# A change to a kernel

A Trainium2 kernel in raw Bass. Each change is traced through the code before it is run; then its result is given, and at the end why.

## The inputs

The reference program's inputs, by name, type and shape:

~~~text
x: float32 [4, 512, 512]
fside_BxSxS_0: float32 [4, 512, 512]
cond_512: float32 [4, 128]
L0_cond_w: float32 [512]
L0_cond_u: float32 [512]
L0_attn_Wq: float32 [512, 512]
L0_attn_Wk: float32 [512, 512]
L0_attn_Wv: float32 [512, 512]
L0_attn_Wg: float32 [512, 512]
L0_attn_Wo: float32 [512, 512]
L0_attn_gamma: float32 [512]
L0_attn_beta: float32 [512]
L0_cond2_w: float32 [512]
L0_cond2_u: float32 [512]
L0_ffn_gate_weight: float32 [16, 512]
L0_ffn_e_score_correction_bias: float32 [16]
L0_ffn_gate_proj: float32 [16, 352, 512]
L0_ffn_up_proj: float32 [16, 352, 512]
L0_ffn_down_proj: float32 [16, 512, 352]
L0_ffn_shared_gate_w: float32 [704, 512]
L0_ffn_shared_up_w: float32 [704, 512]
L0_ffn_shared_down_w: float32 [512, 704]
L1_cond_w: float32 [512]
L1_cond_u: float32 [512]
L1_attn_W_in: float32 [2192, 512]
L1_attn_W_theta: float32 [32, 512]
L1_attn_W_lambda: float32 [16, 512]
L1_attn_W_out: float32 [512, 1024]
L1_attn_B_bias: float32 [1, 64]
L1_attn_C_bias: float32 [1, 64]
L1_attn_A_log: float32 [16]
L1_attn_D_param: float32 [16]
L1_attn_dt_bias: float32 [16]
L1_cond2_w: float32 [512]
L1_cond2_u: float32 [512]
L1_ffn_gate_w: float32 [2048, 512]
L1_ffn_up_w: float32 [2048, 512]
L1_ffn_down_w: float32 [512, 2048]
~~~

## The kernel

This version passes the check below. Parts that the changes do not touch are left out, as marked.

~~~python
from contextlib import ExitStack
import concourse.bass as bass
from concourse import mybir
import numpy as np
F32 = mybir.dt.float32
F32R = mybir.dt.float32r
BF16 = mybir.dt.bfloat16
U32 = mybir.dt.uint32
ALU = mybir.AluOpType
ACT = mybir.ActivationFunctionType
AX = mybir.AxisListType
P = 128
NB, T, D = 4, 512, 512
NC = D // P
NT = T // P
# ... lines 16 to 23 left out
TOPK = 6
SLOTS, HALF = 256, 128
NWH = NB * T * TOPK // SLOTS
NHF = (NB * T * TOPK + NE * (HALF - 1)) // HALF - 2 * NWH
NTL = NWH + NHF
# ... lines 29 to 32 left out
SH, SP_, SN = 16, 64, 64
# ... lines 34 to 42 left out
    def __init__(self, sem, per, unit=1, before=0):
        self.sem, self.per, self.unit, self.before = sem, per, unit, before
    def at(self, b, k):
        return (b * self.per + k + self.before) * self.unit
# ... lines 47 to 59 left out
        row, at, size = np.arange(P), np.arange(P // 2), 1 << i
# ... lines 61 to 85 left out
    at, n = {}, 0
    for k, v in parts.items():
        at[k] = (n, v.shape[1])
# ... lines 89 to 101 left out
def build(nc, A, out, scratch_fq, scratch_mx):
# ... lines 103 to 113 left out
    with ctx:
# ... lines 115 to 118 left out
        def series(name, steps, once=False):
            sem = ctx.enter_context(nc.semaphore(name))
            return [Event(sem, 0 if once else steps, 1, i) for i in range(steps)]
        banks = [ctx.enter_context(nc.psum_tensor(f"bank{i}", [P, 512], F32)) for i in range(8)]
        def bank(i, rows=P):
            return banks[i][0:rows, :]
        passed = ctx.enter_context(nc.semaphore("passed"))
        def hold(eng):
            eng.sem_inc(passed, 1)
        const = sb("const", ctab.shape[1])
        def cst(name, rows=P):
            a, n = cat[name]
            return const[0:rows, a:a + n]
        eps_ln, eps_rms, one = (const[:, cat["eps"][0] + i:cat["eps"][0] + i + 1] for i in range(3))
        xT = sb("xT", NC * T)
        hT = sb("hT", NC * T)
# ... lines 135 to 157 left out
        csl = carve(NT * SH)
        eL = carve(NT * SH)
        ecs = carve(NT * SH)
        dend = carve(NT * SH)
        ncs = carve(NT * SH)
# ... lines 163 to 169 left out
        NTK = NT * TOPK
        at0 = pos[0] - NB * NT - 8 - 2 * NB * NTK - NC - 4 - 5 * NT * SH
        sel_slot = small[:, at0:at0 + NB * NTK]
        sel_e = small[:, at0 + 96:at0 + 96 + NB * NTK]
        base = small[:, at0 + 192:at0 + 192 + NE]
        slot_u = [small[:, at0 + 208 + i * NTK:at0 + 208 + (i + 1) * NTK].bitcast(U) for i in range(2)]
# ... lines 176 to 178 left out
        def w(a, n, parts=P):
            assert a + n <= WCOLS, (a, n)
            return work[0:parts, a:a + n]
        RCOLS = 12288
        parts = sb("parts", RCOLS)
        big = parts[:, :]
# ... lines 185 to 191 left out
        setup_pe, wo_beta = series("setup_pe", 2, once=True)
        setup_act, wo_scaled = series("setup_act", 2, once=True)
# ... lines 194 to 196 left out
        r_half, r_scan, r_done = series("r_dve", 3)
        r_ek, r_eu, r_eu2 = series("r_act", 3)
# ... lines 199 to 204 left out
        x2_ready = ev("x2_ready", NT)
        sig2 = ev("sig2", NT)
        h2_ready = ev("h2_ready", NT)
# ... lines 208 to 238 left out
        ln_mean, ln_var, m_logit, m_pref = series("row_pe", 4)
        ln_sd, m_score = series("row_act", 2)
        *h1_ready, m_mask, m_slot = series("row_dve", NC + 2)
# ... lines 242 to 253 left out
        ids_put = [ev(f"ids_put{i}", NTK, 16) for i in range(2)]
        relaid = ev("relaid", 0, 16)
        e_tab, e_phys, *e_pad = series("e_tab", 5, once=True)
# ... lines 257 to 269 left out
        e_y = ev("e_y", 2)
# ... lines 271 to 273 left out
        y_acc = ev("y_acc", NB * NTK)
        y_sum = ev("y_sum", NT)
        y_tr = ev("y_tr", NT)
        ld_xb = ev("ld_xb", 1, 16)
        ld_r2 = ev("ld_r2", 1, 16)
        ld_r3 = ev("ld_r3", 1, 16)
        ld_sm = ev("ld_sm", 1, 16)
        ld_sw = ev("ld_sw", 4, 16)
        ld_so = ev("ld_so", 2, 16)
        s_proj, s_ms, s_dtavg, s_perm, s_tm, s_cb = series("s_set_pe", 6)
        s_raw, s_sq, s_th, s_ln, s_rms, s_ea, s_sin, s_exps = series("s_set_act", 8)
        s_v, s_dt, s_cs, s_ang, s_bcn, s_rope, s_tmc, s_cst = series("s_set_dve", 8)
        s_xz = ev("s_xz", NT * 4)
        s_silu = ev("s_silu", NT * 4)
        s_shift = ev("s_shift", NT)
        s_xg = ev("s_xg", NT)
        s_csb = ev("s_csb", NT * 4)
        s_exp = ev("s_exp", NT * 4)
        s_free = ev("s_free", NT)
        s_m = ev("s_m", NT * 4)
        s_yd = ev("s_yd", NT)
# ... lines 295 to 322 left out
        def ch(ap, c):
            return ap[:, c * T:(c + 1) * T]
        def r3(ap, n):
            return ap.rearrange("p (a n) -> p a n", n=n)
        def tile_of(x, k):
            return x[:, 0:NC * T].rearrange("p (c t) -> p c t", c=NC)[:, :, k * P:(k + 1) * P]
# ... lines 329 to 331 left out
        tot, at = [], 0
# ... lines 333 to 337 left out
        Am = [w(6144, 2048), big[:, 0:2048]]
# ... lines 339 to 351 left out
        shw = [big[:, 2048 + j * (GUW + DW):2048 + (j + 1) * (GUW + DW)] for j in range(ST)]
# ... lines 353 to 357 left out
        fch = [big[:, 11264 + s * T:11264 + (s + 1) * T] for s in range(2)]
        LEVEL_PIECES = [{i: 6 + 4 * c + n for n, i in enumerate((0, 1, 4, 5))} for c in range(NC - 1)] + [{3: 18, 4: 19}]
# ... lines 360 to 377 left out
        hg = [r3(big[:, a:a + 2 * D], D) for a in (768, 9408)]
        yo = [w(14848 + s * 1024, 1024) for s in range(2)]
        xt = [r3(xT[:, s * 1024:(s + 1) * 1024], SLOTS) for s in range(2)]
        einter = [hT[:, s * 768:(s + 1) * 768] for s in range(2)]
        esg = big[:, 0:768]
# ... lines 383 to 386 left out
        pin = [big[:, PQ + s * 512:PQ + (s + 1) * 512] for s in range(NIN)]
        pq = [big[:, PQ + 2048 + s * 512:PQ + 2560 + s * 512] for s in range(2)]
        pt_ = [big[:, PQ + 3072 + s * 512:PQ + 3584 + s * 512] for s in range(2)]
        pv = [big[:, PQ + 4096 + s * 512:PQ + 4608 + s * 512] for s in range(NQV)]
        pm = [big[:, PQ + 5632 + s * 512:PQ + 6144 + s * 512] for s in range(NQV)]
        pamx = [big[:, PQ + 7168 + s * 64:PQ + 7232 + s * 64] for s in range(NQV)]
        NFQ, NMX = 26, 48
        NPREP = NFQ + NMX
# ... lines 395 to 401 stand in the diff
        wm6 = w(14912, 1024).rearrange("p (c o) -> p c o", c=NC)
        ynT = w(0, 8 * T)
        ynT8 = ynT.rearrange("p (i t) -> p i t", i=8)
        xh = [w(4096 + k * 1024, 1024) for k in range(NT)]
        o = 8192
        Xd = w(o, 1024)
# ... lines 408 to 411 left out
        state = w(o + 4096, 1024, SN)
        tm = w(13312, NT * 3 * SH).rearrange("p (k a h) -> p k a h", k=NT, a=3)
        Btm = w(13504, NT * SN).rearrange("p (k n) -> p k n", k=NT)
        Gm = w(13760, NT * P).rearrange("p (k n) -> p k n", k=NT)
        Dx = w(16320, 1024)
        BCn = small2[0:SN, 0:2 * T].rearrange("p (a t) -> p a t", a=2)
# ... lines 418 to 423 left out
        bsq = w(o, 2 * T, SN).rearrange("p (a t) -> p a t", a=2)
        brs = w(14912, 2 * T, SN).rearrange("p (a t) -> p a t", a=2)
        th = w(o + 1024, T, SN)
        ang = w(o + 1536, T, SN)
        trg = w(o + 2048, 2 * T, SN).rearrange("p (a t) -> p a t", a=2)
        nrd = w(o + 3072, 2 * T, SN).rearrange("p (a t) -> p a t", a=2)
# ... lines 430 to 435 left out
        fw = [big[:, s * 6144:(s + 1) * 6144].rearrange("p (m c o) -> p m c o", m=3, c=4) for s in range(2)]
# ... lines 437 to 450 left out
        LAST = NTL - 3
# ... lines 452 to 463 left out
        def _(sp):
            for dst, src in ((const[:, :], A["consts"]), (condT, A["condT"]),
                             (wu, A["wu"]), (gwT, A["gwT"]),
                             (gate_bias, A["gate_bias"].rearrange("(a n) -> a n", a=1).to_broadcast([P, NE])),
                             (bcb, A["bc_bias"]), (alog, A["A_log"].rearrange("(a n) -> a n", n=1)),
                             (dtb, A["dt_bias"].rearrange("(a n) -> a n", n=1)),
                             (Dbc, A["D_param"].rearrange("(a n) -> a n", a=1).to_broadcast([P, SH]))):
# ... lines 471 to 504 left out
            def store_r(m):
                b, _, c = unit_of(m)
                sp.wait_ge(r_done.sem, r_done.at(m, 1))
                for g in range(2):
                    sp.dma_start(d_r[b, g][:, c, :], ch(R[g], c)).then_inc(st_r[m % 2].sem, 16)
# ... lines 510 to 542 left out
            def first_tiles():
                sp.wait_ge(e_tab.sem, e_tab.at(0, 1))
                for i in range(2):
                    sp.wait_ge(ids_put[i].sem, ids_put[i].at(1, NTK))
# ... lines 547 to 575 left out
            def load_batch(b):
                sp.dma_start(r3(xb[:, :], T), d_x[b]).then_inc(ld_xb.sem, 16)
# ... lines 578 to 585 left out
            for j in range(NTL):
# ... lines 587 to 603 left out
                if j == NTL - 2:
# ... lines 605 to 610 left out
                    for m in (2, 3, 1):
                        sp.dma_start(wzx[:, m, :, :], scratch_fq[m]).then_inc(ld_sw.sem, 16)
                for jj in ([j - 1] if j else []) + ([j] if j == NTL - 1 else []):
                    sp.wait_ge(e_y.sem, e_y.at(jj, 2))
# ... lines 615 to 617 left out
            sp.dma_start(wm6, scratch_fq[6][:, :, 0:256]).then_inc(ld_sm.sem, 16)
            for b in range(NB):
                for m in (2, 0, 1, 3) if b else (0,):
# ... lines 621 to 624 left out
                    sp.dma_start(wzx[:, m, :, :], scratch_fq[m]).then_inc(ld_sw.sem, 16)
                if b == 0:
                    sp.wait_ge(y_sum.sem, y_sum.at(0, NT))
                for m in range(2):
                    sp.dma_start(wout[:, m, :, :], scratch_fq[4 + m]).then_inc(ld_so.sem, 16)
                if b:
                    load_r3(b)
                    sp.wait_ge(x4_ready.sem, x4_ready.at(b - 1, NC))
                    sp.dma_start(out[b - 1], r3(X2[(b - 1) % 2][:, :], T)).then_inc(stored.sem, 16)
                for ib in range(FB):
                    s = ib % 2
                    if ib == 0:
                        sp.wait_ge(s_xz.sem, s_xz.at(b, NT * 4))
# ... lines 638 to 642 left out
                    if ib == 1 and b + 1 < NB:
                        load_batch(b + 1)
                        sp.dma_start(wm6, scratch_fq[6][:, :, 0:256]).then_inc(ld_sm.sem, 16)
            for oc in range(NC):
                sp.wait_ge(x4_ready.sem, x4_ready.at(NB - 1, oc + 1))
                sp.dma_start(out[NB - 1][:, oc, :], ch(X2[(NB - 1) % 2], oc)).then_inc(stored.sem, 16)
            sp.wait_ge(stored.sem, 16 * (NB - 1 + NC))
        @block.tensor
        def _(pe):
            pe.wait_ge(ld_const.sem, 16 * 9)
            idn = cst("ident")
            pe.matmul(bank(0)[:, 0:NB], cst("ones"), condT, start=True, stop=True).then_inc(setup_pe.sem, 1)
# ... lines 655 to 764 left out
            def attention_out(b):
                pe.wait_ge(y_evac.sem, y_evac.at(b * NC + NC - 1, 1))
                pe.matmul(bank(0), cst("avg_d"), ch(yT, NC - 1), start=False, stop=True).then_inc(ln_mean.sem, 1)
# ... lines 768 to 781 left out
            def route_and_share(b):
# ... lines 783 to 805 left out
                for j in range(ST):
# ... lines 807 to 814 left out
                    if j == (0 if b == NB - 1 else 1):
                        pe.wait_ge(m_mask.sem, m_mask.at(b, 1))
                        pe.matmul(bank(7)[:, 64:128], cst("tri"), rk[:, 448:512], start=True, stop=True)
                        pe.matmul(bank(7)[:, 128:192], cst("ones"), rk[:, 448:512], start=True, stop=True)\
# ... lines 819 to 822 left out
            for b in range(NB):
# ... lines 824 to 828 left out
                for k in range(NC):
                    if k == NC - 1:
                        pe.wait_ge(h0_ready.sem, h0_ready.at(b, 2))
                    for m in PIECES[:2]:
                        mm = pe.matmul(bank(PB0[m]), gw[:, m, k, :], ch(hT, k), start=(k == 0), stop=(k == NC - 1))
# ... lines 834 to 845 left out
            def expert_x(j):
# ... lines 847 to 849 left out
                for s in subs(j):
                    if j:
                        pe.wait_ge(e_xt.sem, e_xt.at(j - 1, s + 1))
                    for c in range(NC):
                        mm = pe.transpose(bank(XB[s])[:, c * P:(c + 1) * P], hg[j % 2][:, s, c * P:(c + 1) * P], idn)
# ... lines 855 to 865 left out
            def half_turn(j):
                pe.wait_ge(e_int.sem, j + 1)
                for m in range(EC):
                    n = min(P, EI - m * P)
                    mm = pe.transpose(bank(XB[1])[0:n, m * P:(m + 1) * P], erow(j)[:, m * P:m * P + n], idn)
                mm.then_inc(e_row.sem, 1)
            def expert_down(j):
# ... lines 873 to 877 left out
                for s in subs(j):
                    if j:
                        pe.wait_ge(e_y.sem, e_y.at(j - 1, s + 1))
# ... lines 881 to 886 left out
            def prep_transpose(i):
# ... lines 888 to 890 left out
                for c in range(4):
                    mm = pe.transpose(bank(QB_)[:, c * P:(c + 1) * P], pq[i % 2][:, c * P:(c + 1) * P], idn)
# ... lines 893 to 896 left out
            for j in range(NTL):
# ... lines 898 to 919 left out
                if j + 1 < NTL:
# ... lines 921 to 924 left out
                    expert_down(j - 1)
                for i in prep_tiles(j - 1)[1:]:
                    prep_transpose(i)
            expert_down(NTL - 1)
            def combine(b, k):
                pe.wait_ge(y_sum.sem, y_sum.at(b, k + 1))
# ... lines 931 to 958 stand in the diff
                            mm = pe.matmul(bank(3 + q, SN), cst("avg_n", SN), bsq[:, q, :], start=True, stop=True)
# ... lines 960 to 972 stand in the diff
                            tk = slice(kk * P, (kk + 1) * P)
                            for a, src in enumerate((gmt, bet, cst_)):
                                pe.transpose(bank(2)[:, (kk * 3 + a) * SH:(kk * 3 + a + 1) * SH], src[:, tk],
                                             idn[0:SH, 0:SH])
                            pe.transpose(bank(3)[:, kk * SN:(kk + 1) * SN], BCn[:, 0, tk], idn[0:SN, 0:SN])
                        pe.matmul(bank(4)[:, 0:NT * SH], cst("ones", SH), dl, start=True, stop=True)\
                          .then_inc(s_tm.sem, 1)
                        for kk in range(NT):
                            tk = slice(kk * P, (kk + 1) * P)
                            mm = pe.matmul(bank(5)[:, tk], BCn[:, 0, tk], BCn[:, 1, tk], start=True, stop=True)
                        mm.then_inc(s_cb.sem, 1)
                    if i >= 2:
                        pe.wait_ge(s_silu.sem, s_silu.at(b, i - 1))
                    for kk in range(NC):
                        mm = pe.matmul(bank(6 + i % 2), ch(hT, kk)[:, k * P:(k + 1) * P], wzx[:, m, kk, :],
                                       start=(kk == 0), stop=(kk == NC - 1))
                    mm.then_inc(s_xz.sem, 1)
                pe.wait_ge(s_silu.sem, s_silu.at(b, NT * 4))
                pe.wait_ge(s_cst.sem, s_cst.at(b, 1))
                def x_transpose(t, dst=7):
                    pe.wait_ge(h_tile.sem, h_tile.at(b, t + 1))
                    if t == 2:
                        pe.wait_ge(x3_ready.sem, x3_ready.at(b, NT))
                    if t == 3:
                        pe.wait_ge(f_vx.sem, f_vx.at(b, t))
                    for c in range(NC):
                        mm = pe.transpose(bank(dst)[:, c * P:(c + 1) * P], ch(hT, c)[:, t * P:(t + 1) * P], idn)
                    mm.then_inc(f_tx.sem, 1)
                def xq_transpose(t):
# ... lines 1002 to 1006 left out
                    for c in range(NC):
                        mm = pe.transpose(bank(6)[:, c * P:(c + 1) * P], fqx[t % 2][:, c * P:(c + 1) * P], idn)
# ... lines 1009 to 1021 left out
                def y_transposes(k):
                    pe.wait_ge(s_yn.sem, s_yn.at(b, k + 1))
                    for i in range(8):
                        mm = pe.transpose(bank(2 + i // 4)[:, (i % 4) * P:(i % 4 + 1) * P],
                                          Yt[k % 2][:, i * P:(i + 1) * P], idn)
                    mm.then_inc(s_tr.sem, 1)
                def out_project(k, half):
# ... lines 1029 to 1034 left out
                    for oc in range(2 * half, 2 * half + 2):
                        for i in range(8):
                            mm = pe.matmul(bank(7)[:, oc * P:(oc + 1) * P], wout[:, i // 4, i % 4, oc * P:(oc + 1) * P],
                                           ynT8[:, i, k * P:(k + 1) * P], start=(i == 0), stop=(i == 7))
                    if half:
                        mm.then_inc(s_out.sem, 1)
                for k in range(NT):
# ... lines 1042 to 1044 left out
                    for h in range(2):
                        col = slice(h * 512, (h + 1) * 512)
                        mm = pe.matmul(bank(h), cst("shift"), xh[k][:, col], start=True, stop=(k == 0))
                        if k:
                            mm = pe.matmul(bank(h), cst("edge"), xh[k - 1][:, col], start=False, stop=True)
# ... lines 1050 to 1067 left out
                    else:
                        pe.wait_ge(s_tmc.sem, s_tmc.at(b, 1))
                    for h in range(2):
                        mm = pe.matmul(bank(2 + h), BCn[:, 1, t], state[:, h * 512:(h + 1) * 512],
# ... lines 1072 to 1079 left out
                    if k < NT - 1:
                        pe.wait_ge(s_xdec.sem, s_xdec.at(b, k + 1))
                        for h in range(2):
                            mm = pe.matmul(bank(4 + h, SN), Btm[:, k, :], Xd[:, h * 512:(h + 1) * 512],
# ... lines 1084 to 1092 left out
                def f_transposes(i):
# ... lines 1094 to 1098 left out
                    for c in range(4):
                        mm = pe.transpose(bank(6)[:, c * P:(c + 1) * P], fq[i % 2][:, c * P:(c + 1) * P], idn)
# ... lines 1101 to 1159 left out
        def _(act):
# ... lines 1161 to 1167 left out
            def sigmoids0(b):
# ... lines 1169 to 1171 left out
                for c in range(NC):
                    act.activation(ch(hT, c), ch(X1[b % 2], c), ACT.Sigmoid).then_inc(sig0.sem, 1)
# ... lines 1174 to 1218 left out
            def y_out(u):
                act.wait_ge(g_y.sem, g_y.at(u, 1))
                act.activation(ch(yT, u % NC), bank(6), ACT.Copy).then_inc(y_evac.sem, 1)
            for b in range(NB):
# ... lines 1223 to 1255 left out
                for c in range(NC):
                    act.wait_ge(ln_cent.sem, ln_cent.at(b, c + 1))
                    act.activation(ch(ysq, c), ch(yT, c), ACT.Square).then_inc(ln_sq.sem, 1)
# ... lines 1259 to 1262 left out
                for c in range(NC):
                    act.wait_ge(x1a.sem, x1a.at(b, c + 1))
                    act.activation(ch(H1[b], c), ch(X1[b % 2], c), ACT.Sigmoid).then_inc(sig1.sem, 1)
# ... lines 1266 to 1274 left out
                for j in range(ST):
# ... lines 1276 to 1278 left out
                    act.activation(sgt[j % 2], bank(4), ACT.Silu).then_inc(m_silu.sem, 1)
# ... lines 1280 to 1299 left out
            def expert_y(j):
                for s in subs(j):
# ... lines 1302 to 1306 left out
                    act.activation(yo[j % 2][:, s * D:(s + 1) * D], bank(s), ACT.Copy)\
                       .then_inc(e_y.sem, 2 // len(subs(j)))
# ... lines 1309 to 1314 left out
            for j in range(NTL):
# ... lines 1316 to 1318 left out
                if half_tile(j):
                    act.activation(esg[:, 0:EI], bank(4)[:, 0:EI], ACT.Silu).then_inc(e_silu.sem, 2)
                else:
                    act.activation(esg[:, 0:2 * SLOTS], bank(4), ACT.Silu).then_inc(e_silu.sem, 1)
# ... lines 1323 to 1326 left out
                if not half_tile(j):
                    act.wait_ge(e_up.sem, e_up.at(j, 1))
                    act.activation(esg[:, 2 * SLOTS:3 * SLOTS], bank(5)[:, 0:SLOTS], ACT.Silu).then_inc(e_silu.sem, 1)
                for i in prep_tiles(j):
                    scale_groups(i)
                if j + 1 < NTL:
# ... lines 1333 to 1337 left out
                    prep_out(i)
                if j:
                    expert_y(j - 1)
                for i in prep_tiles(j - 1)[1:]:
                    prep_out(i)
            expert_y(NTL - 1)
# ... lines 1344 to 1351 stand in the diff
                for i in range(2):
                    q = act.activation(bsq[:, i, :], bank(i, SN), ACT.Square)
                q.then_inc(s_sq.sem, 1)
                act.activation(th, bank(2, SN), ACT.Copy)
                act.activation(lamt, bank(2)[96:96 + SH, :], ACT.Sigmoid).then_inc(s_th.sem, 1)
                act.wait_ge(s_v.sem, s_v.at(b, 1))
# ... lines 1358 to 1386 stand in the diff
                        h = k * SH + g * 4 + hh
                        q = act.activation(Md[g][:, hh * P:(hh + 1) * P], bank(CB[g])[:, hh * P:(hh + 1) * P],
                                           ACT.Exp, bias=ncs[:, h:h + 1])
                    q.then_inc(s_exp.sem, 1)
                def normalise(k):
                    act.wait_ge(s_yr.sem, s_yr.at(b, k + 1))
                    act.activation(Yt[k % 2], Yt[k % 2], ACT.Copy, scale=ss[:, 2:3]).then_inc(s_yn.sem, 1)
                def sigmoid3(k):
                    act.wait_ge(x3_ready.sem, x3_ready.at(b, k + 1))
                    act.activation(tile_of(hT, k), tile_of(X2[b % 2], k), ACT.Sigmoid).then_inc(sig3.sem, 1)
                def y_evacuate(k):
                    act.wait_ge(s_tr.sem, s_tr.at(b, k + 1))
                    for i in range(2):
                        q = act.activation(ynT8[:, 4 * i:4 * i + 4, k * P:(k + 1) * P], r3(bank(2 + i), P), ACT.Copy)
# ... lines 1401 to 1421 left out
                for i in range(FB * NT + 1):
# ... lines 1423 to 1427 left out
                    if i < FB * NT:
# ... lines 1429 to 1431 left out
                        act.activation(fs[i % 2], bank(4), ACT.Silu).then_inc(f_silu.sem, 1)
# ... lines 1433 to 1442 left out
        def _(pool):
# ... lines 1444 to 1448 left out
            for b in range(NB):
# ... lines 1450 to 1466 left out
                for i in range(NTK):
                    tk = b * NT + i // TOPK
# ... lines 1469 to 1472 left out
            for j in range(NTL):
# ... lines 1474 to 1482 left out
            def collect(b):
                for n in range(NTK):
                    k = b * NTK + n
                    if b:
                        pool.wait_ge(y_acc.sem, k - NYG + 1)
                    pool.indirect_dma_start(yg[k % NYG] if b else yg0[k], None, d_y,
# ... lines 1489 to 1491 left out
            pool.wait_ge(st_y[0].sem, 16 * ((NTL + 1) // 2))
            pool.wait_ge(st_y[1].sem, 16 * (NTL // 2))
            collect(0)
            for b in range(NB):
                def per_head(dst, src, factor):
                    rows = dst.shape[0]
                    f3 = factor.unsqueeze(2).to_broadcast([rows, SH, SP_])
                    return pool.tensor_tensor(r3(dst, SP_), r3(src, SP_), f3, ALU.mult)
                pool.wait_ge(s_tmc.sem, s_tmc.at(b, 1))
                pool.wait_ge(s_silu.sem, s_silu.at(b, NT * 4))
                per_head(Xg[0], xh[0], tm[:, 0, 0, :]).then_inc(s_gx.sem, 1)
                for k in range(NT):
# ... lines 1504 to 1506 left out
                    per_head(Dx, xh[k], Dbc).then_inc(s_dx.sem, 1)
                    if k < NT - 1:
                        pool.wait_ge(s_xg.sem, s_xg.at(b, k + 1))
                        per_head(Xd, Xg[k % 2], dend[:, hs]).then_inc(s_xdec.sem, 1)
                        per_head(Xg[(k + 1) % 2], xh[k + 1], tm[:, k + 1, 0, :]).then_inc(s_gx.sem, 1)
                        pool.wait_ge(s_yo.sem, s_yo.at(b, k + 1))
                        per_head(state, state, eL[0:SN, hs]).then_inc(s_sdec.sem, 1)
# ... lines 1514 to 1517 left out
        def _(dve):
            tt, ts, stt = dve.tensor_tensor, dve.tensor_scalar, dve.scalar_tensor_tensor
# ... lines 1520 to 1638 left out
            def attention(b):
# ... lines 1640 to 1697 left out
                for c in range(NC):
                    tt(ch(yT, c), ch(yT, c), bank(0), ALU.subtract).then_inc(ln_cent.sem, 1)
# ... lines 1700 to 1704 left out
                def gate1(c):
                    dve.wait_ge(sig1.sem, sig1.at(b, c + 1))
                    tt(ch(H1[b], c), ch(H1[b], c), ch(R[1], c), ALU.mult).then_inc(h1_ready[c].sem, 1)
# ... lines 1708 to 1721 left out
            def route(b):
# ... lines 1723 to 1757 left out
                ts(mask, rnk, TOPK - 0.5, None, ALU.is_lt).then_inc(m_mask.sem, 1)
# ... lines 1759 to 1785 left out
            def place(b):
# ... lines 1787 to 1800 left out
                if b >= 2:
                    dve.wait_ge(ids_put[b % 2].sem, ids_put[b % 2].at(0, NTK))
# ... lines 1803 to 1828 left out
            def tile_tables(whole, wend, oend, wskip, row, orow):
# ... lines 1830 to 1857 left out
                dve.tensor_copy(tile_tab[1][:, 0:NTL], tq).then_inc(e_tab.sem, 1)
            def slot_table(whole, wend, oend, wskip, row, orow):
# ... lines 1860 to 1872 left out
                for dst, coef in ((edge, row), (off, shift), (odd_off, odd_shift)):
                    tt(r3(picked, NE), r3(own, NE), coef.unsqueeze(1).to_broadcast(dims), ALU.mult)
# ... lines 1875 to 1888 left out
            for b in range(NB):
# ... lines 1890 to 1926 left out
                for oc in range(NC):
                    tt(ch(x, oc), ch(x, oc), bank(oc), ALU.add).then_inc(x1b.sem, 1)
# ... lines 1929 to 1931 left out
            def block_scales(i):
# ... lines 1933 to 1937 left out
                if i < NFQ:
                    ts(amx[:, nbk:2 * nbk], amx[:, 0:nbk], low, top, ALU.max, ALU.mult)
                else:
                    ts(amx[:, nbk:2 * nbk], amx[:, 0:nbk], top, low, ALU.mult, ALU.max)
# ... lines 1942 to 1948 left out
            def round_blocks(i):
                v, m, amx = pv[i % NQV], pm[i % NQV], pamx[i % NQV]
                dve.wait_ge(prep_a.sem, i + 1)
                if i < NFQ:
                    ts(v, v, MAGIC - 8.0, MAGIC + 7.0, ALU.max, ALU.min)
# ... lines 1954 to 1956 left out
                    stt(out=r3(pq[i % 2], P), in0=r3(v, P), scalar=MAGIC, in1=bcast(amx[:, 4:8], P),
                        op0=ALU.subtract, op1=ALU.mult).then_inc(prep_q.sem, 1)
                else:
                    ts(m.bitcast(U32), m.bitcast(U32), 0x7F800000, 0x00400000, ALU.bitwise_and, ALU.bitwise_or)
# ... lines 1961 to 1963 left out
                    stt(out=v, in0=m, scalar=E4M3_LOW, in1=v, op0=ALU.max, op1=ALU.subtract, reverse1=True)
# ... lines 1965 to 1970 left out
            for j in range(NTL):
# ... lines 1972 to 1978 left out
                    tt(einter[j % 2][:, 2 * SLOTS:3 * SLOTS], esg[:, 2 * SLOTS:3 * SLOTS], bank(5)[:, SLOTS:2 * SLOTS],
                       ALU.mult)
                    tt(einter[j % 2][:, 0:2 * SLOTS], esg[:, 0:2 * SLOTS], bank(6), ALU.mult).then_inc(e_int.sem, 1)
                for r in ratio_steps(j):
                    ratio_step(r)
                for i in prep_tiles(j):
# ... lines 1985 to 1992 stand in the diff
                    else:
                        dve.wait_ge(y_rows[n // 4].sem, 16 * 4)
                    src = yg[n % NYG] if b else yg0[n]
                    if c == 0:
                        if k >= 2 or b:
                            dve.wait_ge(y_tr.sem, y_tr.at(b, k - 1))
                        q = ts(yacc[k % 2], src, wsel[:, n:n + 1], None, ALU.mult)
                    else:
                        q = stt(out=yacc[k % 2], in0=src, scalar=wsel[:, n:n + 1], in1=yacc[k % 2],
# ... lines 2002 to 2023 stand in the diff
                dve.wait_ge(s_raw.sem, s_raw.at(b, 1))
                ts(vt, vt, dtb, None, ALU.add)
                dve.drain()
                stt(out=nab, in0=vt, scalar=-1.0, in1=vt, op0=ALU.mult, op1=ALU.min).then_inc(s_v.sem, 1)
                dve.wait_ge(s_ln.sem, s_ln.at(b, 1))
                stt(out=dtt, in0=vt, scalar=0.0, in1=nab, op0=ALU.max, op1=ALU.add)
                dve.drain()
                ts(eat, dtt, negA, None, ALU.mult).then_inc(s_dt.sem, 1)
# ... lines 2032 to 2034 left out
                for k in range(NT):
                    t = slice(k * P, (k + 1) * P)
                    dve.tensor_tensor_scan(cst_[:, t], one[0:SH, :].to_broadcast([SH, P]), eat[:, t], 0.0,
                                           ALU.mult, ALU.add)
                ts(lamt, lamt, -1.0, 1.0, ALU.mult, ALU.add)
                dve.drain()
                tt(lamt, lamt, dtt, ALU.mult)
                for k in range(NT):
                    ts(dl[:, k * SH:(k + 1) * SH], cst("ident")[0:SH, 0:SH], cst_[:, (k + 1) * P - 1:(k + 1) * P],
                       None, ALU.mult)
                dve.drain().then_inc(s_cs.sem, 1)
# ... lines 2046 to 2048 left out
                tt(th, th, bank(5, SN), ALU.mult)
                dve.drain()
                dve.tensor_tensor_scan(ang, one[0:SN, :].to_broadcast([SN, T]), th, 0.0, ALU.mult, ALU.add)
                dve.drain()
                inv = 1.0 / (2.0 * np.pi)
                ts(nrd[:, 0, :], ang, inv, None, ALU.mult)
                ts(nrd[:, 1, :], ang, inv, 0.25, ALU.mult, ALU.add)
                dve.drain()
                ts(nrd[:, :, :], nrd[:, :, :], MAGIC, MAGIC, ALU.add, ALU.subtract)
                dve.drain()
                ang2 = ang.unsqueeze(1).to_broadcast([SN, 2, T])
# ... lines 2060 to 2064 left out
                ts(trg[:, 1, :], trg[:, 1, :], float(np.pi / 2), None, ALU.add)
                dve.drain()
                ts(nrd[:, :, :], trg[:, :, :], 3.1415925, -3.1415925, ALU.min, ALU.max).then_inc(s_ang.sem, 1)
# ... lines 2068 to 2070 left out
                for i in range(2):
                    tt(BCn[:, i, :], bank(i, SN), brs[:, i, :], ALU.mult)
                dve.drain()
                for i in range(2):
                    q = ts(BCn[:, i, :], BCn[:, i, :], bcb[:, i:i + 1], None, ALU.add)
                q.then_inc(s_bcn.sem, 1)
                dve.wait_ge(s_perm.sem, s_perm.at(b, 1))
                dve.wait_ge(s_sin.sem, s_sin.at(b, 1))
                for i in range(2):
                    tt(bsq[:, i, :], bank(i, SN), trg[:, 0, :], ALU.mult)
# ... lines 2081 to 2097 stand in the diff
                dve.tensor_copy(csh, cst_)
                dve.drain()
                for n in range(3):
                    q = tt(cs3[32 * n:32 * n + SH], csh.unsqueeze(1).to_broadcast([SH, 4, T]),
                           bcast(cst("every4", SH), T), ALU.mult)
                    if n < 2:
                        tt(csr, csr if n else cst_, csh, ALU.subtract)
                        dve.drain()
                        dve.tensor_copy(csh, csr)
# ... lines 2107 to 2112 stand in the diff
                        dve.wait_ge(ld_r3.sem, 16 * (b + 1))
                    dve.wait_ge(sig3.sem, sig3.at(b, k + 1))
                    tt(tile_of(hT, k), tile_of(hT, k), tile_of(R[3], k), ALU.mult).then_inc(h_tile.sem, 1)
                def residual_tile(k):
                    dve.wait_ge(s_out.sem, s_out.at(b, k + 1))
                    tt(tile_of(X2[b % 2], k), tile_of(X2[b % 2], k), r3(bank(7), P), ALU.add).then_inc(x3_ready.sem, 1)
                for k in range(NT):
                    def masked(g):
                        dve.wait_ge(s_exp.sem, s_exp.at(b, k * 4 + g + 1))
                        m3 = r3(Md[g], P)
                        stt(out=m3, in0=m3, scalar=10000.0, in1=Gm[:, k, :].unsqueeze(1).to_broadcast([P, 4, P]),
# ... lines 2124 to 2130 left out
                    for h in range(2):
                        tt(r3(Xd[:, h * 512:(h + 1) * 512], SP_), r3(bank(h), SP_),
                           bcast(tm[:, k, 1, h * 8:(h + 1) * 8], SP_), ALU.mult)
# ... lines 2134 to 2157 left out
                    tt(r3(y, P), r3(y, P), ynT8[:, :, k * P:(k + 1) * P], ALU.mult).then_inc(s_y.sem, 1)
                    if k < NT - 1:
                        dve.wait_ge(s_sdec.sem, s_sdec.at(b, k + 1))
                        dve.wait_ge(s_st.sem, s_st.at(b, k + 1))
                        for h in range(2):
                            st = state[:, h * 512:(h + 1) * 512]
                            q = tt(st, st, bank(4 + h, SN), ALU.add)
# ... lines 2165 to 2169 left out
                def quantise_x(t, src=7):
# ... lines 2171 to 2176 left out
                    tt(v, v, m, ALU.subtract)
# ... lines 2178 to 2188 left out
                for i in range(FB * NT):
# ... lines 2190 to 2199 left out
                    if b + 1 < NB and i >= 4 and i % 2 and i < 13:
                        weigh(b + 1, (i - 5) // 2)
                    if b + 1 < NB and i >= 7 and i % 2 and i < 15:
                        add_routed(b + 1, (i - 7) // 2)
                    if b + 1 < NB and i >= 8 and i % 2 == 0 and i < 16:
                        gate2(b + 1, (i - 8) // 2)
                for oc in range(NC):
                    dve.wait_ge(f_down.sem, f_down.at(b, FB - 1 + oc + 1))
                    x = ch(X2[b % 2], oc)
# ... lines 2209 to 2267 left out
~~~

## The check

Each version is built for the chip and then run in the instruction-level simulator with its race detector on. The run must end, and the outputs must be finite and agree with the reference within bounds. A version can fail by a data race, a semaphore race, a deadlock, NaN or inf, wrong values, a read of memory that it has not written, or a refusal by the build. The simulator fills memory that was never written with NaN and refuses most reads of bytes that still belong to an earlier tile.

## Change 1, to the kernel above

~~~diff
--- before.py
+++ after.py
@@ -395,7 +395,10 @@
         X2 = [R[0], xT]
         xb = R[1]
         yg = [w(s * 512, 512) for s in range(4)] + [w(14144, 512), small2[:, 2048:2560]]
-        yg0 = [w(s * 512, 512) for s in range(NTK)]
+        yg0 = [w(s * 512, 512) for s in range(TOPK)] + [w(8192 + s * 512, 512) for s in range(9)]\
+            + [w(a, 512) for a in (14144, 15936, 16448)] + [big[:, 8192 + s * 512:8704 + s * 512] for s in range(6)]
+        MS_AT, PERM_AT, TM_AT = (5, 2), (11, 8), (13, 10)
+        SIN_AT, EXPS_AT = (9, 6), (15, 13)
         yacc = [w(13120 + s * 512, 512) for s in range(2)]
         wzx = big[:, 0:8192].rearrange("p (m c o) -> p m c o", m=4, c=NC)
         wout = big[:, 8192:12288].rearrange("p (m c o) -> p m c o", m=2, c=4)
@@ -931,28 +934,42 @@
                 if k:
                     pe.wait_ge(x2_ready.sem, x2_ready.at(b, k))
                 for c in range(NC):
-                    mm = pe.transpose(bank(7)[:, c * P:(c + 1) * P], yacc[k % 2][:, c * P:(c + 1) * P], idn)
+                    mm = pe.transpose(bank(7 if b else 4)[:, c * P:(c + 1) * P], yacc[k % 2][:, c * P:(c + 1) * P], idn)
                 mm.then_inc(y_tr.sem, 1)
+            def small_of_tile(k):
+                pe.wait_ge(h2_ready.sem, h2_ready.at(0, k + 1))
+                for i, (a, n) in enumerate(((0, 64), (64, 64), (128, 128))):
+                    for c in range(NC):
+                        mm = pe.matmul(bank(i, n)[:, k * P:(k + 1) * P], wm6[:, c, a:a + n],
+                                       ch(hT, c)[:, k * P:(k + 1) * P], start=(c == 0), stop=(c == NC - 1))
+                return mm
             pe.wait_ge(prep_c.sem, NPREP)
-            for k in range(NT):
-                combine(0, k)
+            combine(0, 0)
+            pe.wait_ge(ld_sm.sem, ld_sm.at(0, 1))
+            pe.wait_ge(e_y.sem, e_y.at(NTL - 1, 2))
+            small_of_tile(0)
+            pe.wait_ge(ld_sw.sem, ld_sw.at(0, 4))
             for b in range(NB):
-                pe.wait_ge(h2_ready.sem, h2_ready.at(b, NT))
-                pe.wait_ge(ld_sm.sem, ld_sm.at(b, 1))
-                if b == 0:
-                    pe.wait_ge(e_y.sem, e_y.at(NTL - 1, 2))
-                for i, (a, n) in enumerate(((0, 64), (64, 64), (128, 128))):
-                    if b:
+                if b:
+                    pe.wait_ge(h2_ready.sem, h2_ready.at(b, NT))
+                    pe.wait_ge(ld_sm.sem, ld_sm.at(b, 1))
+                    for i, (a, n) in enumerate(((0, 64), (64, 64), (128, 128))):
                         pe.wait_ge(x4_ready.sem, x4_ready.at(b - 1, i + 1))
-                    for k in range(NC):
-                        mm = pe.matmul(bank(i, n), wm6[:, k, a:a + n], ch(hT, k), start=(k == 0), stop=(k == NC - 1))
-                mm.then_inc(s_proj.sem, 1)
-                if b:
+                        for k in range(NC):
+                            mm = pe.matmul(bank(i, n), wm6[:, k, a:a + n], ch(hT, k),
+                                           start=(k == 0), stop=(k == NC - 1))
+                    mm.then_inc(s_proj.sem, 1)
                     pe.wait_ge(x4_ready.sem, x4_ready.at(b - 1, NC))
-                pe.wait_ge(ld_sw.sem, ld_sw.at(b, 4))
+                    pe.wait_ge(ld_sw.sem, ld_sw.at(b, 4))
                 for i in range(NT * 4):
                     k, m = i // 4, (2, 3, 0, 1)[i % 4]
-                    if i == 2:
+                    if b == 0 and 1 <= i < NT:
+                        combine(0, i)
+                    if b == 0 and i == NT - 1:
+                        for kk in range(1, NT):
+                            mm = small_of_tile(kk)
+                        mm.then_inc(s_proj.sem, 1)
+                    if i == MS_AT[b > 0]:
                         pe.wait_ge(s_sq.sem, s_sq.at(b, 1))
                         hold(pe)
                         for q in range(2):
@@ -960,13 +977,13 @@
                         mm.then_inc(s_ms.sem, 1)
                         pe.wait_ge(s_dt.sem, s_dt.at(b, 1))
                         pe.matmul(bank(5, SN), cst("avg_h", SH), dtt, start=True, stop=True).then_inc(s_dtavg.sem, 1)
-                    if i == 8:
+                    if i == PERM_AT[b > 0]:
                         pe.wait_ge(s_bcn.sem, s_bcn.at(b, 1))
                         hold(pe)
                         for q in range(2):
                             mm = pe.matmul(bank(q, SN), cst("rope", SN), BCn[:, q, :], start=True, stop=True)
                         mm.then_inc(s_perm.sem, 1)
-                    if i == 10:
+                    if i == TM_AT[b > 0]:
                         pe.wait_ge(s_rope.sem, s_rope.at(b, 1))
                         hold(pe)
                         for kk in range(NT):
@@ -1344,8 +1361,18 @@
             def sigmoid2(b, k):
                 act.wait_ge(x2_ready.sem, x2_ready.at(b, k + 1))
                 act.activation(tile_of(hT, k), tile_of(X2[b % 2], k), ACT.Sigmoid).then_inc(sig2.sem, 1)
+            def silus(b, i):
+                k, h = i // 4, i % 2
+                act.wait_ge(s_xz.sem, s_xz.at(b, i + 1))
+                if i % 4 < 2:
+                    q = act.activation(xh[k][:, h * 512:(h + 1) * 512], bank(6 + h), ACT.Silu)
+                else:
+                    q = act.activation(ynT8[:, 4 * h:4 * h + 4, k * P:(k + 1) * P], r3(bank(6 + h), P), ACT.Silu)
+                q.then_inc(s_silu.sem, 1)
             for k in range(NT):
                 sigmoid2(0, k)
+                if k < NT - 1:
+                    silus(0, k)
             for b in range(NB):
                 act.wait_ge(s_proj.sem, s_proj.at(b, 1))
                 act.activation(vt, bank(2)[64:64 + SH, :], ACT.Copy).then_inc(s_raw.sem, 1)
@@ -1358,29 +1385,23 @@
                 act.activation(nab, nab, ACT.Exp)
                 act.drain()
                 act.activation(nab, nab, ACT.Ln, bias=one[0:SH, :]).then_inc(s_ln.sem, 1)
-                for i in range(NT * 4):
-                    if i == 2:
+                for i in range(0 if b else NT - 1, NT * 4):
+                    if i == MS_AT[b > 0]:
                         act.wait_ge(s_ms.sem, s_ms.at(b, 1))
                         for q in range(2):
                             mm = act.activation(brs[:, q, :], bank(3 + q, SN), ACT.Sqrt, bias=eps_rms[0:SN, :])
                         mm.then_inc(s_rms.sem, 1)
                         act.wait_ge(s_cs.sem, s_cs.at(b, 1))
                         act.activation(eat, eat, ACT.Exp).then_inc(s_ea.sem, 1)
-                    if i == 6:
+                    if i == SIN_AT[b > 0]:
                         act.wait_ge(s_ang.sem, s_ang.at(b, 1))
                         act.activation(trg[:, :, :], nrd[:, :, :], ACT.Sin).then_inc(s_sin.sem, 1)
-                    if i == 13:
+                    if i == EXPS_AT[b > 0]:
                         act.wait_ge(s_tmc.sem, s_tmc.at(b, 1))
                         act.activation(eL, csl, ACT.Exp)
                         act.activation(dend, dend, ACT.Exp)
                         act.activation(r3(ecs, SH), tm[:, :, 2, :], ACT.Exp).then_inc(s_exps.sem, 1)
-                    k, h = i // 4, i % 2
-                    act.wait_ge(s_xz.sem, s_xz.at(b, i + 1))
-                    if i % 4 < 2:
-                        q = act.activation(xh[k][:, h * 512:(h + 1) * 512], bank(6 + h), ACT.Silu)
-                    else:
-                        q = act.activation(ynT8[:, 4 * h:4 * h + 4, k * P:(k + 1) * P], r3(bank(6 + h), P), ACT.Silu)
-                    q.then_inc(s_silu.sem, 1)
+                    silus(b, i)
                 def decay_exp(k, g):
                     act.wait_ge(s_csb.sem, s_csb.at(b, k * 4 + g + 1))
                     for hh in range(4):
@@ -1985,8 +2006,8 @@
                     round_blocks(i)
                     if i + 2 < NPREP:
                         block_scales(i + 2)
-            def weigh(b, k):
-                for c in range(TOPK):
+            def weigh(b, k, choices=range(TOPK)):
+                for c in choices:
                     n = b * NTK + k * TOPK + c
                     if b:
                         dve.wait_ge(y_rows[n % NYG].sem, 16 * (n // NYG + 1))
@@ -2002,22 +2023,24 @@
                                 op0=ALU.mult, op1=ALU.add)
                     q.then_inc(y_acc.sem, 1)
                     dve.drain()
-                dve.sem_inc(y_sum.sem, 1)
+                if TOPK - 1 in choices:
+                    dve.sem_inc(y_sum.sem, 1)
             def add_routed(b, k):
                 if k == 0:
                     dve.wait_ge(ld_xb.sem, 16 * (b + 1))
                 dve.wait_ge(y_tr.sem, y_tr.at(b, k + 1))
-                tt(tile_of(X2[b % 2], k), tile_of(xb, k), r3(bank(7), P), ALU.add).then_inc(x2_ready.sem, 1)
+                tt(tile_of(X2[b % 2], k), tile_of(xb, k), r3(bank(7 if b else 4), P), ALU.add).then_inc(x2_ready.sem, 1)
             def gate2(b, k):
                 if k == 0:
                     dve.wait_ge(ld_r2.sem, 16 * (b + 1))
                 dve.wait_ge(sig2.sem, sig2.at(b, k + 1))
                 tt(tile_of(hT, k), tile_of(hT, k), tile_of(R[2], k), ALU.mult).then_inc(h2_ready.sem, 1)
             for k in range(NT):
-                weigh(0, k)
-                add_routed(0, k)
+                weigh(0, k, range(TOPK // 2))
                 if k:
                     gate2(0, k - 1)
+                weigh(0, k, range(TOPK // 2, TOPK))
+                add_routed(0, k)
             gate2(0, NT - 1)
             dve.drain()
             for b in range(NB):
@@ -2081,17 +2104,6 @@
                     tt(BCn[:, i, :], BCn[:, i, :], trg[:, 1, :], ALU.mult)
                 dve.drain()
                 tt(BCn[:, :, :], BCn[:, :, :], bsq[:, :, :], ALU.add).then_inc(s_rope.sem, 1)
-                dve.wait_ge(s_tm.sem, s_tm.at(b, 1))
-                dve.tensor_copy(tm[:, :, :, :], bank(2)[:, 0:NT * 3 * SH].rearrange("p (k a h) -> p k a h", k=NT, a=3))
-                dve.tensor_copy(Btm[:, :, :], bank(3)[:, 0:NT * SN].rearrange("p (k n) -> p k n", k=NT))
-                dve.tensor_copy(csl, bank(4)[:, 0:NT * SH])
-                dve.memset(state[:, :], 0.0)
-                dve.drain()
-                ts(r3(ncs, SH), tm[:, :, 2, :], -1.0, None, ALU.mult)
-                tt(r3(dend, SH), r3(csl, SH), tm[:, :, 2, :], ALU.subtract).then_inc(s_tmc.sem, 1)
-                dve.drain()
-                dve.wait_ge(s_cb.sem, s_cb.at(b, 1))
-                tt(Gm[:, :, :], r3(bank(5), P), cst("tri").unsqueeze(1).to_broadcast([P, NT, P]), ALU.mult)
                 dve.memset(gla[0:96, 0:4 * T // 2], 0.0)
                 if b == 0:
                     dve.tensor_copy(sel4, cst("four", 96).unsqueeze(2).to_broadcast([96, 4, P]))
@@ -2107,6 +2119,17 @@
                         dve.drain()
                 q.then_inc(s_cst.sem, 1)
                 dve.drain()
+                dve.wait_ge(s_tm.sem, s_tm.at(b, 1))
+                dve.tensor_copy(tm[:, :, :, :], bank(2)[:, 0:NT * 3 * SH].rearrange("p (k a h) -> p k a h", k=NT, a=3))
+                dve.tensor_copy(Btm[:, :, :], bank(3)[:, 0:NT * SN].rearrange("p (k n) -> p k n", k=NT))
+                dve.tensor_copy(csl, bank(4)[:, 0:NT * SH])
+                dve.memset(state[:, :], 0.0)
+                dve.drain()
+                ts(r3(ncs, SH), tm[:, :, 2, :], -1.0, None, ALU.mult)
+                tt(r3(dend, SH), r3(csl, SH), tm[:, :, 2, :], ALU.subtract).then_inc(s_tmc.sem, 1)
+                dve.drain()
+                dve.wait_ge(s_cb.sem, s_cb.at(b, 1))
+                tt(Gm[:, :, :], r3(bank(5), P), cst("tri").unsqueeze(1).to_broadcast([P, NT, P]), ALU.mult)
                 dve.wait_ge(s_exps.sem, s_exps.at(b, 1))
                 def gate3(k):
                     if k == 0:
~~~

### Trace

**Step 1. Hunks in order.**
- Layout: `yg0` moves from `w(0..12288)` to five regions. New pairs `MS_AT`, `PERM_AT`, `TM_AT`, `SIN_AT`, `EXPS_AT` are indexed by `b > 0`.
- PE: `combine` uses bank 4 for b = 0. `small_of_tile` writes banks 0 to 2 by 128-column slices. Combines 1 to 3 and small tiles 1 to 3 move into the `i` loop.
- PE: three trigger indices become 5/11/13 for b = 0 and stay 2/8/10 otherwise.
- ACT: `silus` is factored out. Trips 0 to 2 of b = 0 run between the `sigmoid2` calls.
- DVE: `weigh` is split in halves, `gate2` sits between them, and `add_routed` reads bank 4 for b = 0.
- DVE: the block that waits `s_tm` and `s_cb` moves below the `s_cst` block.

**Step 2. Does `yg0` have 24 entries, and who else owns the bytes?** 6 + 9 + 3 + 6 = 24 = NTK. The ranges are w 0..3072, 8192..12800, 14144..14656, 15936..16960, and big 8192..11264. `Dx` already reaches w column 17344, so the work bounds hold. `yo[1]` is 15872..16896 and overlaps entries 16 and 17, but Pool waits `st_y[0]` and `st_y[1]` for every tile before `collect(0)`. `hg[1]` is big 9408..10432; its last reads precede the last `e_y`, hence those stores. `wm6` is 14912..15936, which ends exactly where entry 16 begins. `yacc` is 13120..14144, ending where entry 15 begins.

**Step 3. Is big 8192..11264 overwritten early?** `wzx` ends at 8192. `wout` starts there, and its b = 0 load follows `sp.wait_ge(y_sum.sem, y_sum.at(0, NT))`. That increment now fires only when `TOPK - 1 in choices`, after the drain, once per tile. Four increments therefore mean all 24 rows were read. The prep buffers at `PQ` have a hidden base. `expert_y(NTL - 1)` comes after every `prep_out` in ACT's FIFO queue, so the prep compute is over before the final stores.

**Step 4. Do early silus overwrite rows not yet weighed?** `silus(0, 0)` and `silus(0, 1)` write `xh[0]`, w 4096..5120, where no gathered row lies. `silus(0, 2)` writes `ynT8[:, 0:4, 0:128]`, touching w 0..1664, over entries 0 to 3. It follows `sigmoid2(0, 2)`, which waits `x2_ready` = 3, and DVE issues that after all of `weigh(0, 0)`. Later users of 8192 and up (`bsq`, `th`, `trg`, `nrd`, `state`) follow `s_proj`, which follows `h2_ready` = 4 and so every weigh.

**Step 5. Do the three engines lock at b = 0?**
- First trip: `combine(0, 0)` takes `y_sum` 1. DVE adds (`x2_ready` 1), weighs half of tile 1, and `gate2(0, 0)` waits `sig2` 1, which needs only `x2_ready` 1. `small_of_tile(0)` then gets `h2_ready` 1, and xz trip 0 gives `s_xz` 1.
- i = 1: PE needs `y_sum` 2 and `x2_ready` 1. DVE reaches `y_sum` 2 with no new PE work. ACT's `silus(0, 0)` needs `s_xz` 1, already issued.
- i = 2: `y_sum` 3 needs `gate2(0, 1)`, so `sig2` 2; ACT is past `silus(0, 0)`. `weigh(0, 2)` waits `y_tr` 1 before rewriting `yacc[0]`. The matmul then waits `s_silu` 1, already obtainable.
- i = 3: `combine(0, 3)` leads to `x2_ready` 4. ACT passes `silus(0, 2)` on `s_xz` 3, makes `sig2` 4, and `h2_ready` reaches 4. Small tiles 1 to 3 run and `s_proj` fires.

No cycle appears. The SP guard before the m = 0 `wzx` load is left out; the printed SP lines show no wait there on b = 0's projection.

**Step 6. Do the moved indices lock?** ACT resumes at i = 3. PE i = 4 needs `s_silu` 3, already given. At PE i = 5, `s_sq` and `s_dt` come from ACT's preamble and DVE; neither needs more xz work. ACT i = 5 then gets `s_ms`. ACT i = 9 waits `s_ang`, fed through `s_dtavg` from i = 5. PE i = 11 waits `s_bcn`; its later `s_silu` 10 needs ACT i = 9, which needs only `s_ang`. DVE then takes `s_sin` and gives `s_rope`, and PE i = 13 gives `s_tm`. ACT i = 15 waits `s_tmc`; PE trip 15 needs `s_silu` 14, issued before that wait. For b > 0 the values are the old ones.

**Step 7. Bank 4 and the sliced banks.** `combine(0, k)` waits `x2_ready` k, so DVE has read bank 4. Before `combine(0, 0)`, the expert SiLU read bank 4 before `e_int`, which the last expert's down projection needs. `bank(3 + q)` at i = 5 follows `s_sq`, hence `h2_ready` 4, hence `add_routed(0, 3)`. In banks 0 to 2 each slice's group ends before the next `start=True`. The Trainium skill's PSUM page says that flag clears bits over the bank and quadrants, not data, so finished slices survive. ACT reads only after `s_proj`. Banks 6 and 7 are released by `e_int` and `prep_c`.

**Step 8. What did the moved DVE block lose?** Formerly `s_cst` came after the reads of banks 2 to 5; now it comes before. PE still waits `s_silu.at(b, NT * 4)` as well. ACT gives the last silu only after its `s_tmc` wait at 15 or 13. `s_tmc` follows the copies of banks 2, 3 and 4 with a drain, so those three stay ordered.

**Step 9. What about bank 5?** `Gm` reads it after `s_tmc`, and no later DVE increment is among PE's two waits. The next printed writer of bank 5 is `bank(4 + h, SN)`, after `s_xdec`. Pool gives that after `s_xg`, whose producer is left out. The `CB[g]` matmuls and their waits are also left out; a `CB` holding 5 with no further wait at k = 0 would be a race. The printed lines do not show one.

**Step 10. Do `csh`, `csr` and `gla` now collide with PE's transposes?** They are written before the `s_tm` wait, while PE may read `gmt`, `bet`, `cst_`, `BCn` and `dl`. `cst_` is only read in both places. The addresses of `csh` and `csr` are left out, so an alias cannot be shown. `Gm` is later read by `masked` on DVE with other Vector work printed in the loop; whether a drain lies between is also hidden.

**Step 11. Weighing.** No printed line fails. The riskiest printed access is the silu over `ynT8` columns still holding gathered rows, closed by `act.wait_ge(x2_ready.sem, x2_ready.at(b, k + 1))` ahead of it. The residual risk is the bank 5 read behind `s_cst`, which would appear as a race. The forecast is that it passes.

Verdict before the run: it passes the check (chance of passing: 62 in 100).

### Result

The version failed with a data race.

~~~text
RaceCondition: Single-core race (core 0)
READ(sb_small) without proper synchronization with prior op WRITE(sb_small) which is DVE instruction #2309, but this READ is only synchronized with DVE instructions through #2306.
Prior Instruction I-23005 : DVE TensorCopy out=[dt.float32@sb_small_set+301:[[1024, 128], [1, 64]]] in=[dt.float32@bank4_set:[[512, 128], [1, 64]]] 
Current Instruction I-15944 : ACT Activation wait:S[s_set_dve]>=7 out=[dt.float32@sb_small_set+365:[[1024, 128], [1, 64]]] in=[dt.float32@sb_small_set+301:[[1024, 128], [1, 64]], 0, 1, 0] func=ActivationFunctionType.Exp 
~~~

## Trying a fix

ACT's Exp from `csl` into `eL` waits `s_set_dve` >= 7, yet its read is not ordered after DVE's copy #2309 from bank 4 into `csl`. `series` numbers events by position: `s_tmc` is 7, `s_cst` 8. The change moved the `s_tmc` block below `s_cst`, so the seventh increment is now `s_cst`'s, made before the copies. The order in `series` must follow the code: swap the two names, which corrects every wait by name. The move also put `Gm`, a bank 5 read, after both increments, so PE's waits no longer cover it and the drain formerly between it and `masked` is likely missing. Incrementing `s_tmc` on `Gm` mends both: ACT's last silu and `s_exps` follow it. The PE and ACT series keep their order.

~~~diff
--- before.py
+++ after.py
@@ -283,5 +283,5 @@
         s_proj, s_ms, s_dtavg, s_perm, s_tm, s_cb = series("s_set_pe", 6)
         s_raw, s_sq, s_th, s_ln, s_rms, s_ea, s_sin, s_exps = series("s_set_act", 8)
-        s_v, s_dt, s_cs, s_ang, s_bcn, s_rope, s_tmc, s_cst = series("s_set_dve", 8)
+        s_v, s_dt, s_cs, s_ang, s_bcn, s_rope, s_cst, s_tmc = series("s_set_dve", 8)
         s_xz = ev("s_xz", NT * 4)
         s_silu = ev("s_silu", NT * 4)
@@ -2127,8 +2127,9 @@
                 dve.drain()
                 ts(r3(ncs, SH), tm[:, :, 2, :], -1.0, None, ALU.mult)
-                tt(r3(dend, SH), r3(csl, SH), tm[:, :, 2, :], ALU.subtract).then_inc(s_tmc.sem, 1)
+                tt(r3(dend, SH), r3(csl, SH), tm[:, :, 2, :], ALU.subtract)
                 dve.drain()
                 dve.wait_ge(s_cb.sem, s_cb.at(b, 1))
-                tt(Gm[:, :, :], r3(bank(5), P), cst("tri").unsqueeze(1).to_broadcast([P, NT, P]), ALU.mult)
+                tt(Gm[:, :, :], r3(bank(5), P), cst("tri").unsqueeze(1).to_broadcast([P, NT, P]), ALU.mult)\
+                  .then_inc(s_tmc.sem, 1)
                 dve.wait_ge(s_exps.sem, s_exps.at(b, 1))
                 def gate3(k):
~~~

With `s_cst` at 7 and `s_tmc` at 8, ACT and Pool wait for the copies, `dend` and `Gm`; the drain before `Gm` finishes the earlier writes. No lock arises: PE issues `s_tm` and `s_cb` in one trip with no printed wait between them. What remains is hidden: an alias of `csh`, `csr` or `gla` with operands PE still reads, or a left-out wait that took `s_cst` to cover the whole set. A pass is more likely than not. Chance of passing: 77 in 100.

The patched version passed the check.

The run confirms the swap and the moved increment together; neither was tested alone, and the patched version was not run on a chip. The swap cures the fault, Pool's read of `tm` included. Whether `Gm` needed the increment stays open: the try's missing drain was a guess at left-out lines. What is given up is overlap: ACT's three Exp steps that end in `s_exps`, the silus after them and Pool's first product now also wait for `s_cb` and `Gm`.

## Why change 1 failed

A counting wait knows only how many increments came, as the printed `at` returns `(b * self.per + k + self.before) * self.unit`. Before the change, DVE's code order matched the list, and `s_cst` came after the `Gm` read, covering bank 5 for PE.

The fault is real on a chip too: the Trainium skill's architecture page says engines synchronise only through semaphores and that unsynced access is a real hazard. `csl` could be stale.

The trace in hindsight. Step 8 went wrong. It said "`s_tmc` follows the copies of banks 2, 3 and 4 with a drain, so those three stay ordered", assuming that a wait named `s_tmc` is met by the increment of that name. Step 6 used the same name for ACT trip 15. Pool's `pool.wait_ge(s_tmc.sem, s_tmc.at(b, 1))` before reading `tm` had the same gap, which neither step examined. The PE wait on `s_cst` was really a wait for 8, which the moved `s_tmc` increment met, so it covered the three copies but not `Gm`.

Step 9's bank 5 suspicion and step 10's question about a drain were fair: no printed wait at that point covered the `Gm` read. Whether either raced was not run and depends on left-out lines. The patched version closes both by incrementing on `Gm`: PE's wait for the last silu and DVE's wait for `s_exps` then come after it. Step 11's "No printed line fails" was false: the wait, the read of `csl` and the moved increment are all printed, and they were not counted among its risks.

To carry over. When a change reorders increments that share one counting semaphore through a helper such as `series`, work out each wait's number and count which increment reaches it. The name on the wait proves nothing.
